# A change to a kernel

A Trainium2 kernel in raw Bass for eight cores. Each change is traced through the code before it is run; then its result is given, and at the end why.

## The inputs

From the reference program:

~~~python
kernel_name = 'mk_recurrent_d1_jaxref_1024_42da5b'
def setup_inputs(seed: int = 0):
    np.random.seed(seed)
    _w = jnp.asarray
    def _L0_attn_setup():
        import jax, jax.numpy as jnp
        import numpy as np
        DIM_IN, DIM_OUT, DIM_INNER = (1024, 1024, 512)
        key = jax.random.key(seed)
        k1, k2, k3, k4 = jax.random.split(key, 4)
        x = jax.random.normal(k1, (4, 2048, DIM_IN), dtype=jnp.float32)
        w_qkv = jax.random.uniform(k2, (DIM_INNER * 3, DIM_IN), dtype=jnp.float32, minval=-1.0, maxval=1.0) / np.sqrt(DIM_IN)
        w_out = jax.random.uniform(k3, (DIM_OUT, DIM_INNER), dtype=jnp.float32, minval=-1.0, maxval=1.0) / np.sqrt(DIM_INNER)
        b_out = jax.random.uniform(k4, (DIM_OUT,), dtype=jnp.float32, minval=-1.0, maxval=1.0) / np.sqrt(DIM_INNER)
        return {'x': x, 'w_qkv': w_qkv, 'w_out': w_out, 'b_out': b_out}
    _L0_attn_in = _L0_attn_setup()
    def _L0_ffn_setup():
        import jax, jax.numpy as jnp
        import numpy as np
        DIM = 1024
        HIDDEN = 3072
        SCALE = 1.0 / 127.0
        def _dequant(w_int, dtype):
            return w_int.astype(dtype) * jnp.asarray(SCALE, dtype)
        key = jax.random.key(seed)
        k_x, k_g, k_u, k_d = jax.random.split(key, 4)
        x = jax.random.normal(k_x, (4, 2048, DIM), dtype=jnp.float32)
        w_gate = jax.random.randint(k_g, (HIDDEN, DIM), -127, 128, dtype=jnp.int32)
        w_up = jax.random.randint(k_u, (HIDDEN, DIM), -127, 128, dtype=jnp.int32)
        w_down = jax.random.randint(k_d, (DIM, HIDDEN), -127, 128, dtype=jnp.int32)
        return {'x': x, 'w_gate': w_gate, 'w_up': w_up, 'w_down': w_down}
    _L0_ffn_in = _L0_ffn_setup()
    _d = {
        "L0_attn_x": _L0_attn_in["x"],
        "L0_attn_w_qkv": _L0_attn_in["w_qkv"],
        "L0_attn_w_out": _L0_attn_in["w_out"],
        "L0_attn_b_out": _L0_attn_in["b_out"],
        "L0_ffn_w_gate": _L0_ffn_in["w_gate"],
        "L0_ffn_w_up": _L0_ffn_in["w_up"],
        "L0_ffn_w_down": _L0_ffn_in["w_down"],
    }
    _x0 = _d["L0_attn_x"]
    _d["L0_attn_x"] = jax.random.normal(jax.random.fold_in(jax.random.key(seed), 1), (8, 2048, 1024), dtype=_x0.dtype)
    del _x0
    return _d
~~~

## The kernel

This version passes the check below. Parts that the changes do not touch are left out, as marked.

~~~python
import math
import contextlib
import numpy as np
import concourse.bass as bass
import concourse.mybir as mybir
import concourse.bass_utils as _bu
from concourse.bass_utils import run_bass_kernel_spmd
F32 = mybir.dt.float32
FP16 = mybir.dt.float16
I32 = mybir.dt.int32
AF = mybir.ActivationFunctionType
ALU = mybir.AluOpType
AX = mybir.AxisListType
T = 2048
D = 1024
DQ = 512
HID = 3072
NT = T // 128
KD = D // 128
KQ = DQ // 128
EPS = 1e-5
C_ATT = 1.0 / math.sqrt(DQ)
C127 = 1.0 / 127.0
C127SQ = 1.0 / (127.0 * 127.0)
NEG = -1.0e30
SA = 64.0
SP = 16.0
SG = 1.0 / 16.0
SD = 64.0
SH = 1.0 / 512.0
ENGINES = ("sy", "gp", "te", "ve", "se")
A11, A12, A22, S1, S2, S3, S4 = range(7)
LEFT = {1: A11, 2: A12, 3: S4, 4: A22, 5: S1, 6: S2, 7: S3}
B11, B12, B21, B22 = range(4)
T1, T2, T3, N4 = range(4)
RIGHT = {1: ("b", B11), 2: ("b", B21), 3: ("b", B22), 4: ("t", N4),
         5: ("t", T1), 6: ("t", T2), 7: ("t", T3)}
NTB = 4
NCELL = 6
CELL_STEPS = [("g", 1), ("g", 6), ("g", 5), ("u", 1), ("u", 6), ("u", 5), ("g", 2),
              ("g", 3), ("g", 7), ("u", 2), ("u", 3), ("u", 7), ("g", 4), ("u", 4)]
DOWN_STEPS = [1, 6, 5, 7, 3, 4, 2]
NSLOT = NCELL * len(CELL_STEPS) + NCELL * len(DOWN_STEPS)
NGRP = NSLOT // 2
RING = 11
class Queues:
    def __init__(self):
        self.ops = {e: [] for e in ENGINES}
        self.cnt = {}
        self.seen = {e: {} for e in ENGINES}
    def sem(self, name):
        self.cnt[name] = 0
    def wait(self, eng, *toks):
        for tok in toks:
            if tok is None:
                continue
            sem, val = tok
            assert 0 < val <= self.cnt[sem], (eng, tok, self.cnt[sem])
            if self.seen[eng].get(sem, 0) < val:
                self.seen[eng][sem] = val
                self.ops[eng].append(("w", sem, val))
    def op(self, eng, fn, inc=True):
        sem = {"te": "pe", "ve": "ve", "se": "se", "gp": "gp"}[eng]
        self.ops[eng].append(("c", fn, sem if inc else None, 1))
        if not inc:
            return None
        self.cnt[sem] += 1
        return (sem, self.cnt[sem])
    def dma(self, eng, out, in_, sem):
        self.ops[eng].append(("c", lambda e: e.dma_start(out=out, in_=in_), sem, 16))
        self.cnt[sem] += 16
        return (sem, self.cnt[sem])
    def tok(self, sem):
        return (sem, self.cnt[sem])
def build_program():
    nc = bass.Bass("TRN2", target_bir_lowering=False)
    x_d = nc.dram_tensor("x", [T, D], F32, kind="ExternalInput")
    wqkvT_d = nc.dram_tensor("wqkvT", [D, 3 * DQ], F32, kind="ExternalInput")
    woutT_d = nc.dram_tensor("woutT", [DQ, D], F32, kind="ExternalInput")
    brow_d = nc.dram_tensor("brow", [1, D], F32, kind="ExternalInput")
    wprep_d = nc.dram_tensor("wprep", [3 * NCELL, 128, 4, 1024], I32, kind="ExternalInput")
    ident_d = nc.dram_tensor("ident", [128, 128], F32, kind="ExternalInput")
    mask_d = nc.dram_tensor("mask", [128, 128], F32, kind="ExternalInput")
    out_d = nc.dram_tensor("out", [T, D], F32, kind="ExternalOutput")
    sscr_d = nc.dram_tensor("sscr", [T, D], F32)
    xs_d = nc.dram_tensor("xs_scr", [8, 128, 2, 7, 4, 128], FP16)
    wst_d = nc.dram_tensor("wst_scr", [128, NSLOT, 1024], FP16)
    off = [16896]
    def place(name, shape, dtype, at=None):
        nbytes = int(np.prod(shape[1:])) * mybir.dt.size(dtype)
        o = off[0] if at is None else at
        o = (o + 31) // 32 * 32
        t = nc.alloc_sbuf_tensor_at(name, list(shape), dtype, offset=o)
        off[0] = max(off[0], o + nbytes)
        assert off[0] <= 229200, (name, off[0])
        return t.ap()
    ident = place("identf", [128, 128], F32)
# ... lines 98 to 102 left out
    st12 = place("st12", [128, 4, 12], F32)
    mv = place("mv", [128, 4, 2], F32)
    stdv = place("stdv", [128, 4], F32)
    inv = place("inv", [128, 4], F32)
    negmi = place("negmi", [128, 4], F32)
# ... lines 108 to 111 left out
    epsb = place("epsb", [128, 1], F32)
    warm = place("warm", [128, 1], F32)
    base = (off[0] + 31) // 32 * 32
    def at(kb):
        return base + int(kb * 1024)
    xnT = (place("xnT_hi", [128, NT, KD, 128], FP16, at=at(0)),
           place("xnT_lo", [128, NT, KD, 128], FP16, at=at(32)))
    qT = (place("qT_hi", [128, KQ, T], FP16, at=at(64)), place("qT_lo", [128, KQ, T], FP16, at=at(80)))
    kT = (place("kT_hi", [128, KQ, T], FP16, at=at(96)), place("kT_lo", [128, KQ, T], FP16, at=at(112)))
    vtk = (place("v_hi", [128, NT, DQ], FP16, at=at(128)), place("v_lo", [128, NT, DQ], FP16, at=at(144)))
    afp = place("a_fp", [128, 4, 512], F32, at=at(96))
    sfp = [place(f"s_fp{i}", [128, 4, 512], F32, at=at(104 + 8 * i)) for i in range(2)]
    ssp = place("s_sp", [128, 2, 4, 512], FP16, at=at(120))
    wvf = place("wvf", [128, KD, DQ], F32, at=at(64))
    wvh = place("wvh", [128, KD, DQ], FP16, at=at(80))
    wvl = place("wvl", [128, KD, DQ], FP16, at=at(88))
    R3 = 160
    xt = [place("xt0", [128, 2, D], F32, at=at(R3)), place("xt1", [128, 2, D], F32, at=at(R3 + 33))]
    xnsc = place("xnsc", [128, 2, D], F32, at=at(R3 + 8))
    pfull = place("pfull", [128, T], F32, at=at(R3))
    pT = (place("pT_hi", [128, NT, 128], FP16, at=at(R3 + 8)),
          place("pT_lo", [128, NT, 128], FP16, at=at(R3 + 12)))
    wqf = place("wqf", [128, 2, KD, 128], F32, at=at(R3 + 16))
    wqh = place("wqh", [128, 2, KD, 128], FP16, at=at(R3 + 24))
    wql = place("wql", [128, 2, KD, 128], FP16, at=at(R3 + 28))
    wo = [[place(f"wo_{n}{hw}", [128, D], FP16, at=at(R3 + o)) for hw, o in enumerate(os)]
# ... lines 138 to 162 left out
    ps = nc.alloc_psum_tensor("ps", [128, 4096], F32).ap()
    psA = ps[:, 0:2048]
    psB = ps[:, 2048:3072]
    psC = ps[:, 3072:4096]
    def bank(b):
        return ps[:, b * 512:(b + 1) * 512]
    k = Queues()
    sems = (["pe", "ve", "se", "gp", "dC", "dC2", "dX0", "dX1", "dX2", "dX3", "dWq0", "dWq1", "dWv0", "dWv1", "dWo", "dS0", "dS1",
             "dP0", "dP1", "dQ0", "dQ1", "dZ0", "dZ1", "dXS", "dE0", "dE1", "dL0", "dL1"]
            + [f"dO{i}" for i in range(8)]
            + [f"rg{i}" for i in range(RING)])
    for s in sems:
        k.sem(s)
    def copy(eng, out, in_, scale=None):
        if eng == "se":
            if scale is None:
                return k.op("se", lambda e: e.activation(out, in_, AF.Copy))
            return k.op("se", lambda e: e.activation(out, in_, AF.Copy, scale=scale))
        return k.op("ve", lambda e: e.tensor_copy(out, in_))
    def tt(out, a, b, op):
        return k.op("ve", lambda e: e.tensor_tensor(out, a, b, op))
    def gp_tt(out, a, b, op):
        return k.op("gp", lambda e: e.tensor_tensor(out, a, b, op))
    def stt(out, a, sc, b, op0, op1):
        return k.op("ve", lambda e: e.scalar_tensor_tensor(out, a, sc, b, op0, op1))
    def mm(out, lhsT, rhs, start, stop, inc=False, shared=False):
        return k.op("te", lambda e: e.matmul(out, lhsT, rhs, start=start, stop=stop,
                                             skip_group_check=shared), inc=inc)
    def mm_group(out, terms):
        n = len(terms)
        tok = None
        for j, (lhsT, rhs) in enumerate(terms):
            tok = mm(out, lhsT, rhs, j == 0, j == n - 1, inc=(j == n - 1))
        return tok
    def three(a, b):
        return [(a[0], b[0]), (a[0], b[1]), (a[1], b[0])]
    x_r = x_d.ap().rearrange("(i p) d -> i p d", p=128)
    wq_r = wqkvT_d.ap().rearrange("(c p) e -> p c e", p=128)
    NP = NT // 2
    x_tok = {}
    ln_used = {}
    wq_tok = [None] * 8
    wsplit = [None] * 8
    wuse = [None] * 8
    def x_load(z):
        for h in range(2):
            if z >= 2:
                k.wait("sy", ln_used[z - 2, h])
            x_tok[z, h] = k.dma("sy", xt[z % 2][:, h], x_r[z + 8 * h], f"dX{2 * (z % 2) + h}")
    def wq_load(mi):
        if mi >= 2:
            k.wait("sy", wsplit[mi - 2])
        wq_tok[mi] = k.dma("sy", wqf[:, mi % 2], wq_r[:, :, mi * 128:(mi + 1) * 128], f"dWq{mi % 2}")
    x_load(0)
    t_const = k.dma("sy", ident, ident_d.ap(), "dC")
    t_wv = [k.dma("sy", wvf[:, 4 * h:4 * h + 4], wq_r[:, 4 * h:4 * h + 4, 1024:1536], f"dWv{h}") for h in range(2)]
    x_load(1)
    k.dma("sy", maskt, mask_d.ap(), "dC2")
    t_rows = k.dma("sy", brow, brow_d.ap(), "dC2")
    wq_load(0)
    wq_load(1)
    t_ones = k.op("ve", lambda e: e.memset(ones1, 1.0))
    t_eps = k.op("ve", lambda e: e.memset(epsb, EPS))
    k.wait("se", t_eps)
    k.op("se", lambda e: e.activation(warm, epsb, AF.Sqrt, bias=epsb))
    def w_split(mi):
        k.wait("ve", wq_tok[mi])
        if mi >= 2:
            k.wait("ve", wuse[mi - 2])
        t = k.op("ve", lambda e: e.tensor_scalar_mul(wqh[:, mi % 2], wqf[:, mi % 2], SA))
        k.wait("ve", t)
        wsplit[mi] = stt(wql[:, mi % 2], wqf[:, mi % 2], SA, wqh[:, mi % 2], ALU.mult, ALU.subtract)
    def wv_split(h):
        c = slice(4 * h, 4 * h + 4)
        if h == 0:
            k.wait("ve", t_wv[h])
            t = k.op("ve", lambda e: e.tensor_scalar_mul(wvh[:, c], wvf[:, c], SA))
        else:
            k.wait("se", t_wv[h])
            t = copy("se", wvh[:, c], wvf[:, c], scale=SA)
        k.wait("ve", t, t_wv[h])
        return stt(wvl[:, c], wvf[:, c], SA, wvh[:, c], ALU.mult, ALU.subtract)
    ln_std = {}
    ln_inv = {}
    def ln_stats(z):
        for h in range(2):
            s = 2 * (z % 2) + h
            src = xt[z % 2][:, h]
            k.wait("ve", x_tok[z, h])
            k.op("ve", lambda e, s=s, src=src: e.bn_stats(st12[:, s, 0:6], src[:, 0:512]))
            t = k.op("ve", lambda e, s=s, src=src: e.bn_stats(st12[:, s, 6:12], src[:, 512:1024]))
            k.wait("ve", t)
            t = k.op("ve", lambda e, s=s: e.bn_aggr(mv[:, s], st12[:, s]))
            k.wait("se", t)
            if z >= 2:
                k.wait("se", ln_inv[z - 2, h])
            ln_std[z, h] = k.op("se", lambda e, s=s: e.activation(stdv[:, s:s + 1], mv[:, s, 1:2], AF.Sqrt, bias=epsb))
    def ln_factors(z):
        for h in range(2):
            s = 2 * (z % 2) + h
            k.wait("ve", ln_std[z, h])
            if z >= 2:
                k.wait("ve", ln_used[z - 2, h])
            t = k.op("ve", lambda e, s=s: e.reciprocal(inv[:, s:s + 1], stdv[:, s:s + 1]))
            k.wait("ve", t)
            ln_inv[z, h] = k.op("ve", lambda e, s=s: e.tensor_scalar(negmi[:, s:s + 1], mv[:, s, 0:1], inv[:, s:s + 1],
                                                                     -1.0, ALU.mult, ALU.mult))
    pe_turn = {}
    def ln_apply(z):
        for h in range(2):
            s = 2 * (z % 2) + h
            k.wait("se", ln_inv[z, h])
            if z:
                k.wait("se", pe_turn[z - 1, h])
            ln_used[z, h] = k.op("se", lambda e, s=s, h=h: e.activation(
                xnsc[:, h], xt[z % 2][:, h], AF.Identity, bias=negmi[:, s:s + 1], scale=inv[:, s:s + 1]))
    ps_free = {0: None, 1: None}
    def turn_pair(z):
        for h in range(2):
            pst = (psC, psB)[h]
            k.wait("te", ln_used[z, h], ps_free[h], t_const)
            for c in range(KD):
                o = pst[:, c * 128:(c + 1) * 128]
                i_ = xnsc[:, h, c * 128:(c + 1) * 128]
                pe_turn[z, h] = k.op("te", lambda e, o=o, i_=i_: e.transpose(o, i_, ident), inc=(c % 4 == 3))
                if c == 3:
                    pe_turn[z, "first"] = pe_turn[z, h]
    xn_ok = {}
    s_tok = {}
    spill = {}
    def evac_act(z):
        for h in range(2):
            for half in range(2):
                cs = slice(4 * half, 4 * half + 4)
                src = (psC, psB)[h][:, half * 512:(half + 1) * 512].rearrange("p (c n) -> p c n", c=4)
                k.wait("se", pe_turn[z, h])
                s_tok[h, half] = copy("se", xnT[0][:, z + 8 * h, cs], src)
    def evac_ve(z):
        for h in range(2):
            for half in range(2):
                cs = slice(4 * half, 4 * half + 4)
                src = (psC, psB)[h][:, half * 512:(half + 1) * 512].rearrange("p (c n) -> p c n", c=4)
                k.wait("ve", s_tok[h, half])
                ps_free[h] = xn_ok[z + 8 * h] = tt(xnT[1][:, z + 8 * h, cs], src, xnT[0][:, z + 8 * h, cs],
                                                   ALU.subtract)
    s4_ok = {}
    shi = {}
    slo = {}
    def sums(z):
        t = []
        for h in range(2):
            k.wait("gp", xn_ok[z + 8 * h], s4_ok.get(z - 1))
            t.append(gp_tt(afp[:, 2 * h:2 * h + 2].rearrange("p a n -> p (a n)"),
                           xnT[0][:, z + 8 * h].rearrange("p c n -> p (c n)"),
                           xnT[1][:, z + 8 * h].rearrange("p c n -> p (c n)"), ALU.add))
        a11, a12, a21, a22 = (afp[:, j] for j in range(4))
        out = sfp[z % 2]
        k.wait("gp", *t, shi.get(z - 2), slo.get(z - 2))
        t1 = gp_tt(out[:, 0], a21, a22, ALU.add)
        gp_tt(out[:, 2], a11, a21, ALU.subtract)
        k.wait("gp", t1)
        t2 = gp_tt(out[:, 1], out[:, 0], a11, ALU.subtract)
        k.wait("gp", t2)
        s4_ok[z] = gp_tt(out[:, 3], a12, out[:, 1], ALU.subtract)
    def sums_split(z):
        k.wait("se", s4_ok[z], spill.get(z - 1))
        shi[z] = copy("se", ssp[:, 0], sfp[z % 2])
        k.wait("gp", shi[z], spill.get(z - 1))
        slo[z] = gp_tt(ssp[:, 1], sfp[z % 2], ssp[:, 0], ALU.subtract)
        for hl in range(2):
            k.wait("sy", xn_ok[z], xn_ok[z + 8], slo[z])
            k.dma("sy", xs_d.ap()[z, :, hl, 0:2], xnT[hl][:, z].rearrange("p (a c) n -> p a c n", a=2), f"dZ{z % 2}")
            k.dma("sy", xs_d.ap()[z, :, hl, 2], xnT[hl][:, z + 8, 4:8], f"dZ{z % 2}")
            spill[z] = k.dma("sy", xs_d.ap()[z, :, hl, 3:7],
                             ssp[:, hl].rearrange("p s (c n) -> p s c n", c=4), f"dZ{z % 2}")
    bank_free = {}
    def v_group(tc, b):
        k.wait("te", xn_ok[tc], *bank_free.get(b, ()))
        terms = []
        for kc in range(KD):
            terms.append((kc, three([xnT[0][:, tc, kc], xnT[1][:, tc, kc]], [wvh[:, kc], wvl[:, kc]])))
        for kc, three_ in terms:
            k.wait("te", wv_ok[kc // 4])
            for q, (a, w) in enumerate(three_):
                fin = kc == KD - 1 and q == 2
                t = mm(bank(b), a, w, kc == 0 and q == 0, fin, inc=fin)
        return t
    def evac_hi(b, t, dst, before=()):
        k.wait("se", t, *before)
        return copy("se", dst[0], bank(b))
    def evac_lo(b, t_hi, dst):
        k.wait("ve", t_hi)
        t = tt(dst[1], bank(b), dst[0], ALU.subtract)
        bank_free[b] = (t,)
        return t
    ln_stats(0)
    ln_factors(0)
    ln_apply(0)
    wv_ok = [wv_split(0)]
    turn_pair(0)
    evac_act(0)
    evac_ve(0)
    wv_ok.append(wv_split(1))
    ln_stats(1)
    sums(0)
    ln_factors(1)
    ln_apply(1)
    x_load(2)
    ln_stats(2)
    ln_factors(2)
    for z in range(1, NP + 1):
        last = z == NP
        if not last and z > 1:
            turn_pair(z)
        vt = []
        for h in range(2):
            b = 2 * (z % 2) + h
            vt.append((b, v_group(z - 1 + 8 * h, b)))
            if z == 1 and h == 0:
                turn_pair(z)
        if not last:
            evac_act(z)
            evac_ve(z)
            sums(z)
        if z + 1 < NP:
            ln_apply(z + 1)
            if z + 2 < NP:
                x_load(z + 2)
        vd = [[vtk[hl][:, z - 1 + 8 * h] for hl in range(2)] for h in range(2)]
        th = evac_hi(*vt[0], vd[0])
        evac_lo(vt[0][0], th, vd[0])
        if 2 < z + 2 < NP:
            ln_stats(z + 2)
        th = evac_hi(*vt[1], vd[1])
        evac_lo(vt[1][0], th, vd[1])
        sums_split(z - 1)
        if 2 < z + 2 < NP:
            ln_factors(z + 2)
        if z == NP - 2:
            w_split(0)
        if z == NP - 1:
            w_split(1)
    NUNIT = 3 * NCELL
    NEARLY = 7
# ... lines 407 to 411 left out
    def prep_load(u):
        if u >= NEARLY:
            k.wait("gp", pe_qkv)
        if u >= 2:
            k.wait("gp", st_tok[u - 2])
        else:
            k.wait("gp", pe_ln)
        ld_tok[u] = k.dma("gp", pb[u % 2 + (2 if u >= NEARLY else 0)], wprep_d.ap()[u], f"dP{u % 2}")
    def prep_slot(u, pr):
        kind, c = u // NCELL, u % NCELL
        if kind == 2:
            return NCELL * len(CELL_STEPS) + NCELL * DOWN_STEPS.index(pr) + c
        return len(CELL_STEPS) * c + CELL_STEPS.index(("gu"[kind], pr))
    def prep_unit(u):
# ... lines 426 to 428 left out
        if early:
            k.wait("ve", st_tok[u - 1] if u else ln_used[NP - 1, 1])
        if u >= NEARLY + 2:
            k.wait("ve", st_tok[u - 2])
# ... lines 433 to 437 left out
        a4 = ve_unit[u] = tt(t_[:, N4], b[:, B21], t_[:, T2], ALU.subtract)
        k.wait("sy", ld_tok[u], a4)
        for pr in range(1, 8):
            where, j = RIGHT[pr]
# ... lines 442 to 458 left out
    def sc_base(i):
        return 1024 if i < 8 and i % 2 else 0
    def scores(i):
        qi = slice(i * 128, (i + 1) * 128)
        ncols = (i + 1) * 128
        for b in range((ncols + 511) // 512):
            nb = min(512, ncols - b * 512)
            kj = slice(b * 512, b * 512 + nb)
            lo = sc_base(i) + b * 512
            k.wait("te", kq_ok[i // 4], *sc_free[lo // 512])
            terms = []
            for kc in range(KQ):
                terms += three([qT[0][:, kc, qi], qT[1][:, kc, qi]], [kT[0][:, kc, kj], kT[1][:, kc, kj]])
            pe_sc[i] = mm_group(ps[:, lo:lo + nb], terms)
    def sc_mask(i):
        lo = sc_base(i) + i * 128
        dg = ps[:, lo:lo + 128]
        k.wait("ve", pe_sc[i])
        ve_mask[i] = tt(dg, dg, maskt, ALU.add)
    def softmax(i):
# ... lines 479 to 484 left out
        t = k.op("ve", lambda e: e.tensor_scalar_mul(negcm, negmax, C_ATT / (SA * SA)))
# ... lines 486 to 490 left out
        if i >= 2:
            k.wait("se", inv_ok[i - 2])
        se_exp[i] = k.op("se", lambda e: e.activation(pfull[:, 0:(i + 1) * 128], row, AF.Exp, bias=negcm,
                                                      scale=C_ATT / (SA * SA), accum_out=rsum[i % 2]))
        for b in range((i + 4) // 4):
            sc_free[sc_base(i) // 512 + b] = (se_exp[i],)
    prep_load(0)
    prep_load(1)
    k.wait("te", t_ones, t_rows, ps_free[1])
    for n in range(2):
        t_b = mm(psB[:, n * 512:(n + 1) * 512], ones1, brow[:, n * 512:(n + 1) * 512], True, True, inc=(n == 1))
    k.wait("se", t_b)
    se_bbc = copy("se", b_bc, psB)
    bank_free[4] = bank_free[5] = (se_bbc,)
    bank_free[6] = bank_free[7] = (ps_free[0],)
    all_ok = (xn_ok[NP - 1], xn_ok[NT - 1])
    k_room = (slo[NP - 1], spill[NP - 2], spill[NP - 1])
    wo_r = woutT_d.ap().rearrange("(c p) o -> p c o", p=128)
    def wo_split(hw):
        k.wait("se", t_wo, wsplit[6], wsplit[7], wuse[6], wuse[7] if hw == 3 else None)
        t = copy("se", wo[0][hw], wof[hw], scale=SD)
        k.wait("ve", t)
        wo_lo[hw] = stt(wo[1][hw], wof[hw], SD, wo[0][hw], ALU.mult, ALU.subtract)
    grp = 0
    for mi in range(8):
        if 1 <= mi < 7:
            w_split(mi + 1)
        for n in range(4):
            b = grp % 8
            k.wait("te", wsplit[mi], *all_ok, *bank_free.get(b, ()))
            terms = []
            for kc in range(KD):
                terms += three([wqh[:, mi % 2, kc], wql[:, mi % 2, kc]],
                               [xnT[0][:, 4 * n:4 * n + 4, kc], xnT[1][:, 4 * n:4 * n + 4, kc]])
            t = mm_group(bank(b), terms)
            cols = slice(n * 512, (n + 1) * 512)
            dst = [x[:, mi % 4, cols] for x in (qT if mi < 4 else kT)]
            room = k_room if mi >= 4 else ()
            t = evac_hi(b, t, dst, room)
            k.wait("ve", *room)
            t = evac_lo(b, t, dst)
            if mi == 7:
                kq_ok[n] = t
                if n == 0:
# ... lines 535 to 552 left out
        if mi == 6:
            k.wait("sy", st_tok[NEARLY - 1], st_tok[NEARLY - 2], ve_unit[NEARLY - 1])
            for hw in range(KQ):
                t_wo = k.dma("sy", wof[hw], wo_r[:, hw], "dWo")
# ... lines 557 to 560 left out
    wo_split(3)
    k.wait("gp", k.tok("dZ0"), k.tok("dZ1"), pe_qkv)
    prep_load(NEARLY)
    prep_load(NEARLY + 1)
    ring_tok = [None] * (NTB * NGRP)
    ring_use = [None] * (NTB * NGRP)
    RING_A = 8
    def ring_load(n):
        if n >= NTB * NGRP:
            return
        gi = n % NGRP
        if n >= RING:
            k.wait("sy", ring_use[n - RING])
        elif n >= RING_A:
            k.wait("sy", k.tok("pe"), *stl_sent)
        if n < RING:
            k.wait("sy", st_tok[NUNIT - 1], st_tok[NUNIT - 2])
        ring_tok[n] = k.dma("sy", ring[n % RING], wst_d.ap()[:, 2 * gi:2 * gi + 2], f"rg{n % RING}")
    def turn(i, g, ready):
        b = 4 + g % 2
        k.wait("te", se_exp[i], *tr_free[b])
        jmax = min(4, i + 1 - g * 4)
        for j4 in range(jmax):
# ... lines 584 to 588 left out
        src = bank(b).rearrange("p (c n) -> p c n", c=4)[:, 0:jmax]
# ... lines 590 to 598 left out
    def values(i, ready):
        nonlocal av_free
        k.wait("te", *av_free)
        for j in range(i + 1):
            if j % 4 == 0:
                k.wait("te", ready[j // 4])
            for m in range(KQ):
                o = bank(6)[:, m * 128:(m + 1) * 128]
# ... lines 607 to 618 left out
    def project(i, n2):
        nonlocal out_free
        cols = slice(n2 * 512, (n2 + 1) * 512)
        oa = oaT[i % 2]
        k.wait("te", oa_ok[i], *out_free)
        terms = []
        for kc in range(KQ):
# ... lines 626 to 630 left out
        if n2 == 1:
            k.wait("sy", t)
            stl_sent[i % 2] = k.dma("sy", sscr_d.ap()[i * 128:(i + 1) * 128], stl[i % 2], f"dS{i % 2}")
    unit_at = {2, 4, 6, 7, 8, 9, 10, 11, 12, 13, 14}
# ... lines 635 to 651 left out
        inv_ok[i] = k.op("ve", lambda e, iv=iv: e.tensor_scalar_mul(iv, iv, 1.0 / (SA * SP * SG * SD)))
# ... lines 653 to 678 left out
    GB = {"g": (0, 1, 2), "u": (3, 4, 5)}
    DB = {1: (6, 7), 2: (6, 7), 6: (1, 4), 7: (1, 4), 4: (1, 4), 5: (2, 5), 3: (2, 5)}
# ... lines 681 to 685 left out
    def product(tb, kind, pr):
        b = GB[kind][{1: 0, 2: 0, 6: 1, 7: 1, 4: 1, 5: 2, 3: 2}[pr]]
        n, s = divmod(slot_no[0], 2)
        slot_no[0] += 1
        k.wait("te", ring_tok[n], xs_tok, free[b])
        c = LEFT[pr]
        for hp in range(2):
# ... lines 693 to 703 left out
    def tail_ops(c, tk):
        t_s1 = [None]
        def s12():
            k.wait("ve", tk["h21"], *d_busy.get("f34", ()))
            t = tt(fh[:, S1], u_s1, fh[:, A22], ALU.add)
            k.wait("ve", t, tk["h11"])
            t_s1[0] = tt(fh[:, S2], fh[:, S1], fh[:, A11], ALU.subtract)
        def s34():
            k.wait("ve", *d_busy.get("f56", ()))
            tk["s3"] = tt(fh[:, S3], fh[:, A11], u_s1, ALU.subtract)
            k.wait("ve", t_s1[0], tk["h12"])
            tk["s4"] = tt(fh[:, S4], fh[:, A12], fh[:, S2], ALU.subtract)
        def dst(hl, lo, hi):
            return hA[hl][:, lo:hi, 2 * c:2 * c + 2].rearrange("p s a n -> p s (a n)")
        def hi_a():
            k.wait("se", pe_down, tk["h22"], tk["h11"], tk["h12"])
            tk["ha"] = copy("se", dst(0, 0, 3), fh[:, 0:3])
        def hi_s():
            k.wait("se", tk["s4"])
            tk["hs"] = copy("se", dst(0, 3, 7), fh[:, 3:7])
        def lo_a():
            k.wait("ve", tk["ha"])
            tk["la"] = h_ready[(c, "a")] = tt(dst(1, 0, 3), fh[:, 0:3], dst(0, 0, 3), ALU.subtract)
        def lo_s():
            k.wait("ve", tk["hs"])
            h_ready[(c, "s")] = tt(dst(1, 3, 7), fh[:, 3:7], dst(0, 3, 7), ALU.subtract)
        return {0: [s12], 1: [s34, hi_a], 2: [lo_a, hi_s], 3: [lo_s]}
    def silu(out, in_, scale):
        return k.op("se", lambda e: e.activation(out, in_, AF.Silu, scale=scale))
    def cell(tb, c, tail, prev):
        tk = {}
        for idx, (kind, pr) in enumerate(CELL_STEPS):
            t = product(tb, kind, pr)
            a, b, g = (bank(x) for x in GB[kind])
            if kind == "g":
                if pr == 1:
                    k.wait("se", t, prev.get("c21g"))
                    tk["s1g"] = copy("se", g_s1, a)
                    free[0] = tk["s1g"]
                elif pr == 6:
                    k.wait("ve", t, tk["s1g"], prev.get("h12"))
                    free[1] = tk["u2g"] = tt(g_u2, b, g_s1, ALU.add)
                elif pr == 5:
                    k.wait("ve", t, tk["s1g"], prev.get("h22"))
                    free[2] = tk["s15g"] = tt(g_s15, g, g_s1, ALU.add)
                elif pr == 2:
                    k.wait("se", t, prev.get("h21"))
                    free[0] = tk["sg11"] = silu(g_c11, a, C127)
                elif pr == 3:
# ... lines 753 to 766 left out
            else:
                if pr == 1:
                    k.wait("se", t, prev.get("s3"))
                    free[3] = tk["s1u"] = copy("se", u_s1, a)
                elif pr == 6:
# ... lines 772 to 776 left out
                elif pr == 2:
                    k.wait("ve", t, tk["sg11"], prev.get("ha"), prev.get("la"))
                    free[3] = tk["h11"] = stt(fh[:, A11], a, SH, g_c11, ALU.mult, ALU.mult)
                elif pr == 3:
# ... lines 781 to 809 left out
    def sx_load(n):
        if n >= len(all_blk):
            return
        ti, hb = all_blk[n]
        if n >= 2:
            k.wait("gp", sx_use[n - 2])
        k.wait("gp", *s_all)
        k.dma("gp", sx[n % 2][:, 0], s_q[ti, hb], f"dL{n % 2}")
        sx_tok[n] = k.dma("gp", sx[n % 2][:, 1], x_q[ti, hb], f"dL{n % 2}")
# ... lines 819 to 821 left out
    def finish_block(buf, t_g):
# ... lines 823 to 829 left out
        eng = "sy" if n >= len(all_blk) - 2 else "gp"
        k.wait(eng, t)
        o_tok[n] = k.dma(eng, o_q[ti, hb], buf, f"dE{n % 2}" if eng == "sy" else f"dO{n % 8}")
        sx_load(n + 2)
        return o_tok[n]
    SC = C127SQ / SH
    def down(tb, tail):
        nonlocal pe_down
        tk = {}
        for idx, pr in enumerate(DOWN_STEPS):
# ... lines 840 to 846 left out
            for js in ((0,), (1,)) if split else ((0, 1),):
                for u in range(NCELL):
                    n, s = divmod(first_slot + u, 2)
                    k.wait("te", ring_tok[n], *(free[banks[j]] for j in js), h_ready[(u, "a" if c < 3 else "s")])
                    for hp in range(2):
                        w = ring[n % RING][:, s, hp * 512:(hp + 1) * 512]
# ... lines 853 to 866 left out
            for j in range(2):
                b = bank(banks[j])
                t = ts[j]
                if pr == 1:
                    k.wait("se", t, d_busy.get(("s1", j)))
                    free[banks[j]] = tk["s1", j] = copy("se", d_s1[j], b)
                elif pr == 6:
# ... lines 874 to 878 left out
                elif pr == 2:
                    k.wait("se", t, d_busy.get(("g", j)))
                    free[banks[j]] = x = silu(d_g[j], b, SC)
                    done.append((d_g[j], x))
# ... lines 883 to 899 left out
    for tb in range(NTB):
# ... lines 901 to 906 left out
        if tb + 1 < NTB:
            k.wait("gp", pe_cells)
            for pr in range(2):
                t_xs = k.dma("gp", xs[:, pr], xs_d.ap()[2 * (tb + 1) + pr], "dXS")
# ... lines 911 to 913 left out
    for s in sems:
        if s.startswith("d") or s.startswith("rg"):
            k.wait("sy", k.tok(s))
    with contextlib.ExitStack() as stack:
        sem_objs = {s: stack.enter_context(nc.semaphore(s)) for s in k.cnt}
        block = stack.enter_context(nc.Block())
        def body(eng_name):
            def run(eng):
                for item in k.ops[eng_name]:
                    if item[0] == "w":
                        eng.wait_ge(sem_objs[item[1]], item[2])
                    else:
                        _, fn, inc, amt = item
                        ins = fn(eng)
                        if inc is not None:
                            ins.then_inc(sem_objs[inc], amt)
            return run
        block.sync(body("sy"))
        block.gpsimd(body("gp"))
        block.tensor(body("te"))
# ... lines 934 to 936 left out
_PROG_CACHE = {}
def _lay_gu(w):
    a = w.T.reshape(2, 4, 128, 2, NCELL, 2, 128)
    a = a.transpose(4, 2, 0, 3, 5, 1, 6)
    return a.reshape(NCELL, 128, 4, 1024)
def _lay_d(w):
    a = w.T.reshape(2, NCELL, 2, 128, 2, 512)
    a = a.transpose(1, 3, 0, 4, 2, 5)
    return a.reshape(NCELL, 128, 4, 1024)
# ... lines 946 to 955 left out
    ident = np.eye(128, dtype=np.float32)
# ... lines 957 to 971 left out
~~~

## The check

Each version is built for the chip and then run in the instruction-level simulator with its race detector on. The run must end, and the outputs must be finite and agree with the reference within bounds. A version can fail by a data race, a semaphore race, a deadlock, NaN or inf, wrong values, a read of memory that it has not written, or a refusal by the build. The simulator fills memory that was never written with NaN and refuses most reads of bytes that still belong to an earlier tile.

## Change 1, to the kernel above

~~~diff
--- before.py
+++ after.py
@@ -119,12 +119,13 @@
     qT = (place("qT_hi", [128, KQ, T], FP16, at=at(64)), place("qT_lo", [128, KQ, T], FP16, at=at(80)))
     kT = (place("kT_hi", [128, KQ, T], FP16, at=at(96)), place("kT_lo", [128, KQ, T], FP16, at=at(112)))
     vtk = (place("v_hi", [128, NT, DQ], FP16, at=at(128)), place("v_lo", [128, NT, DQ], FP16, at=at(144)))
-    afp = place("a_fp", [128, 4, 512], F32, at=at(96))
+    a_ev = place("a_ev", [128, D], F32, at=at(96))
+    a_od = [place(f"a_od{i}", [128, D], F32, at=at(72 + 4 * i)) for i in range(2)]
     sfp = [place(f"s_fp{i}", [128, 4, 512], F32, at=at(104 + 8 * i)) for i in range(2)]
-    ssp = place("s_sp", [128, 2, 4, 512], FP16, at=at(120))
-    wvf = place("wvf", [128, KD, DQ], F32, at=at(64))
+    ssp = [place(f"s_sp{i}", [128, 2, 4, 512], FP16, at=at(o)) for i, o in enumerate((88, 120))]
+    wvf = place("wvf", [128, KD, DQ], F32, at=at(128))
     wvh = place("wvh", [128, KD, DQ], FP16, at=at(80))
-    wvl = place("wvl", [128, KD, DQ], FP16, at=at(88))
+    wvl = place("wvl", [128, KD, DQ], FP16, at=at(64))
     R3 = 160
     xt = [place("xt0", [128, 2, D], F32, at=at(R3)), place("xt1", [128, 2, D], F32, at=at(R3 + 33))]
     xnsc = place("xnsc", [128, 2, D], F32, at=at(R3 + 8))
@@ -167,7 +168,7 @@
     def bank(b):
         return ps[:, b * 512:(b + 1) * 512]
     k = Queues()
-    sems = (["pe", "ve", "se", "gp", "dC", "dC2", "dX0", "dX1", "dX2", "dX3", "dWq0", "dWq1", "dWv0", "dWv1", "dWo", "dS0", "dS1",
+    sems = (["pe", "ve", "se", "gp", "dC", "dC2", "dX0", "dX1", "dX2", "dX3", "dWq0", "dWq1", "dWv0", "dWv1", "dWv2", "dWv3", "dWo", "dS0", "dS1",
              "dP0", "dP1", "dQ0", "dQ1", "dZ0", "dZ1", "dXS", "dE0", "dE1", "dL0", "dL1"]
             + [f"dO{i}" for i in range(8)]
             + [f"rg{i}" for i in range(RING)])
@@ -204,23 +205,24 @@
     wq_tok = [None] * 8
     wsplit = [None] * 8
     wuse = [None] * 8
-    def x_load(z):
-        for h in range(2):
-            if z >= 2:
-                k.wait("sy", ln_used[z - 2, h])
-            x_tok[z, h] = k.dma("sy", xt[z % 2][:, h], x_r[z + 8 * h], f"dX{2 * (z % 2) + h}")
+    def x_load(z, h):
+        eng = "sy"
+        if z >= 2:
+            eng = "se"
+            k.wait("se", ln_used[z - 2, h])
+        x_tok[z, h] = k.dma(eng, xt[z % 2][:, h], x_r[z + 8 * h], f"dX{2 * (z % 2) + h}")
     def wq_load(mi):
         if mi >= 2:
             k.wait("sy", wsplit[mi - 2])
         wq_tok[mi] = k.dma("sy", wqf[:, mi % 2], wq_r[:, :, mi * 128:(mi + 1) * 128], f"dWq{mi % 2}")
-    x_load(0)
+    x_load(0, 0)
+    x_load(0, 1)
     t_const = k.dma("sy", ident, ident_d.ap(), "dC")
-    t_wv = [k.dma("sy", wvf[:, 4 * h:4 * h + 4], wq_r[:, 4 * h:4 * h + 4, 1024:1536], f"dWv{h}") for h in range(2)]
-    x_load(1)
+    t_wv = [k.dma("sy", wvf[:, 2 * q:2 * q + 2], wq_r[:, 2 * q:2 * q + 2, 1024:1536], f"dWv{q}") for q in range(4)]
+    x_load(1, 0)
+    x_load(1, 1)
     k.dma("sy", maskt, mask_d.ap(), "dC2")
     t_rows = k.dma("sy", brow, brow_d.ap(), "dC2")
-    wq_load(0)
-    wq_load(1)
     t_ones = k.op("ve", lambda e: e.memset(ones1, 1.0))
     t_eps = k.op("ve", lambda e: e.memset(epsb, EPS))
     k.wait("se", t_eps)
@@ -232,120 +234,119 @@
         t = k.op("ve", lambda e: e.tensor_scalar_mul(wqh[:, mi % 2], wqf[:, mi % 2], SA))
         k.wait("ve", t)
         wsplit[mi] = stt(wql[:, mi % 2], wqf[:, mi % 2], SA, wqh[:, mi % 2], ALU.mult, ALU.subtract)
-    def wv_split(h):
-        c = slice(4 * h, 4 * h + 4)
-        if h == 0:
-            k.wait("ve", t_wv[h])
-            t = k.op("ve", lambda e: e.tensor_scalar_mul(wvh[:, c], wvf[:, c], SA))
+    wv_hi = [None] * 4
+    wv_ok = [None] * 4
+    def wv_round(eng, q):
+        c = slice(2 * q, 2 * q + 2)
+        k.wait(eng, t_wv[q])
+        if eng == "ve":
+            wv_hi[q] = k.op("ve", lambda e: e.tensor_scalar_mul(wvh[:, c], wvf[:, c], SA))
         else:
-            k.wait("se", t_wv[h])
-            t = copy("se", wvh[:, c], wvf[:, c], scale=SA)
-        k.wait("ve", t, t_wv[h])
-        return stt(wvl[:, c], wvf[:, c], SA, wvh[:, c], ALU.mult, ALU.subtract)
+            wv_hi[q] = copy("se", wvh[:, c], wvf[:, c], scale=SA)
+    def wv_rest(q):
+        c = slice(2 * q, 2 * q + 2)
+        k.wait("ve", wv_hi[q], t_wv[q])
+        wv_ok[q] = stt(wvl[:, c], wvf[:, c], SA, wvh[:, c], ALU.mult, ALU.subtract)
     ln_std = {}
     ln_inv = {}
-    def ln_stats(z):
-        for h in range(2):
-            s = 2 * (z % 2) + h
-            src = xt[z % 2][:, h]
-            k.wait("ve", x_tok[z, h])
-            k.op("ve", lambda e, s=s, src=src: e.bn_stats(st12[:, s, 0:6], src[:, 0:512]))
-            t = k.op("ve", lambda e, s=s, src=src: e.bn_stats(st12[:, s, 6:12], src[:, 512:1024]))
-            k.wait("ve", t)
-            t = k.op("ve", lambda e, s=s: e.bn_aggr(mv[:, s], st12[:, s]))
-            k.wait("se", t)
-            if z >= 2:
-                k.wait("se", ln_inv[z - 2, h])
-            ln_std[z, h] = k.op("se", lambda e, s=s: e.activation(stdv[:, s:s + 1], mv[:, s, 1:2], AF.Sqrt, bias=epsb))
-    def ln_factors(z):
-        for h in range(2):
-            s = 2 * (z % 2) + h
-            k.wait("ve", ln_std[z, h])
-            if z >= 2:
-                k.wait("ve", ln_used[z - 2, h])
-            t = k.op("ve", lambda e, s=s: e.reciprocal(inv[:, s:s + 1], stdv[:, s:s + 1]))
-            k.wait("ve", t)
-            ln_inv[z, h] = k.op("ve", lambda e, s=s: e.tensor_scalar(negmi[:, s:s + 1], mv[:, s, 0:1], inv[:, s:s + 1],
-                                                                     -1.0, ALU.mult, ALU.mult))
+    def ln_stats(z, h):
+        s = 2 * (z % 2) + h
+        src = xt[z % 2][:, h]
+        k.wait("ve", x_tok[z, h])
+        k.op("ve", lambda e: e.bn_stats(st12[:, s, 0:6], src[:, 0:512]))
+        t = k.op("ve", lambda e: e.bn_stats(st12[:, s, 6:12], src[:, 512:1024]))
+        k.wait("ve", t)
+        t = k.op("ve", lambda e: e.bn_aggr(mv[:, s], st12[:, s]))
+        k.wait("se", t)
+        if z >= 2:
+            k.wait("se", ln_inv[z - 2, h])
+        ln_std[z, h] = k.op("se", lambda e: e.activation(stdv[:, s:s + 1], mv[:, s, 1:2], AF.Sqrt, bias=epsb))
+    def ln_factors(z, h):
+        s = 2 * (z % 2) + h
+        k.wait("ve", ln_std[z, h])
+        if z >= 2:
+            k.wait("ve", ln_used[z - 2, h])
+        t = k.op("ve", lambda e: e.reciprocal(inv[:, s:s + 1], stdv[:, s:s + 1]))
+        k.wait("ve", t)
+        ln_inv[z, h] = k.op("ve", lambda e: e.tensor_scalar(negmi[:, s:s + 1], mv[:, s, 0:1], inv[:, s:s + 1],
+                                                            -1.0, ALU.mult, ALU.mult))
     pe_turn = {}
-    def ln_apply(z):
-        for h in range(2):
-            s = 2 * (z % 2) + h
-            k.wait("se", ln_inv[z, h])
-            if z:
-                k.wait("se", pe_turn[z - 1, h])
-            ln_used[z, h] = k.op("se", lambda e, s=s, h=h: e.activation(
-                xnsc[:, h], xt[z % 2][:, h], AF.Identity, bias=negmi[:, s:s + 1], scale=inv[:, s:s + 1]))
-    ps_free = {0: None, 1: None}
-    def turn_pair(z):
-        for h in range(2):
-            pst = (psC, psB)[h]
-            k.wait("te", ln_used[z, h], ps_free[h], t_const)
-            for c in range(KD):
-                o = pst[:, c * 128:(c + 1) * 128]
-                i_ = xnsc[:, h, c * 128:(c + 1) * 128]
-                pe_turn[z, h] = k.op("te", lambda e, o=o, i_=i_: e.transpose(o, i_, ident), inc=(c % 4 == 3))
-                if c == 3:
-                    pe_turn[z, "first"] = pe_turn[z, h]
+    def ln_apply(z, h):
+        s = 2 * (z % 2) + h
+        k.wait("se", ln_inv[z, h])
+        if z:
+            k.wait("se", pe_turn[z - 1, h])
+        ln_used[z, h] = k.op("se", lambda e: e.activation(
+            xnsc[:, h], xt[z % 2][:, h], AF.Identity, bias=negmi[:, s:s + 1], scale=inv[:, s:s + 1]))
+    ps_free = {0: (), 1: ()}
+    def turn_rows(z, h):
+        pst = (psC, psB)[h]
+        k.wait("te", ln_used[z, h], *ps_free[h], t_const)
+        for c in range(KD):
+            o = pst[:, c * 128:(c + 1) * 128]
+            i_ = xnsc[:, h, c * 128:(c + 1) * 128]
+            pe_turn[z, h] = k.op("te", lambda e, o=o, i_=i_: e.transpose(o, i_, ident), inc=(c % 4 == 3))
+            if c == 3:
+                pe_turn[z, h, "first"] = pe_turn[z, h]
     xn_ok = {}
     s_tok = {}
     spill = {}
-    def evac_act(z):
-        for h in range(2):
-            for half in range(2):
-                cs = slice(4 * half, 4 * half + 4)
-                src = (psC, psB)[h][:, half * 512:(half + 1) * 512].rearrange("p (c n) -> p c n", c=4)
-                k.wait("se", pe_turn[z, h])
-                s_tok[h, half] = copy("se", xnT[0][:, z + 8 * h, cs], src)
-    def evac_ve(z):
-        for h in range(2):
-            for half in range(2):
-                cs = slice(4 * half, 4 * half + 4)
-                src = (psC, psB)[h][:, half * 512:(half + 1) * 512].rearrange("p (c n) -> p c n", c=4)
-                k.wait("ve", s_tok[h, half])
-                ps_free[h] = xn_ok[z + 8 * h] = tt(xnT[1][:, z + 8 * h, cs], src, xnT[0][:, z + 8 * h, cs],
-                                                   ALU.subtract)
     s4_ok = {}
+    od_ok = {}
+    def evac_act(z, h):
+        for half in range(2):
+            cs = slice(4 * half, 4 * half + 4)
+            src = (psC, psB)[h][:, half * 512:(half + 1) * 512].rearrange("p (c n) -> p c n", c=4)
+            k.wait("se", pe_turn[z, h] if half else pe_turn[z, h, "first"])
+            s_tok[h, half] = copy("se", xnT[0][:, z + 8 * h, cs], src)
+    def evac_ve(z, h):
+        for half in range(2):
+            cs = slice(4 * half, 4 * half + 4)
+            src = (psC, psB)[h][:, half * 512:(half + 1) * 512].rearrange("p (c n) -> p c n", c=4)
+            k.wait("ve", s_tok[h, half])
+            xn_ok[z + 8 * h] = tt(xnT[1][:, z + 8 * h, cs], src, xnT[0][:, z + 8 * h, cs], ALU.subtract)
+        ps_free[h] = (xn_ok[z + 8 * h],)
+    def keep_odd(z):
+        k.wait("se", pe_turn[z, 1], s4_ok.get(z - 2))
+        od_ok[z] = copy("se", a_od[z % 2], psB)
+        ps_free[1] += (od_ok[z],)
     shi = {}
     slo = {}
     def sums(z):
-        t = []
-        for h in range(2):
-            k.wait("gp", xn_ok[z + 8 * h], s4_ok.get(z - 1))
-            t.append(gp_tt(afp[:, 2 * h:2 * h + 2].rearrange("p a n -> p (a n)"),
-                           xnT[0][:, z + 8 * h].rearrange("p c n -> p (c n)"),
-                           xnT[1][:, z + 8 * h].rearrange("p c n -> p (c n)"), ALU.add))
-        a11, a12, a21, a22 = (afp[:, j] for j in range(4))
+        k.wait("gp", xn_ok[z], s4_ok.get(z - 1))
+        t = gp_tt(a_ev, xnT[0][:, z].rearrange("p c n -> p (c n)"), xnT[1][:, z].rearrange("p c n -> p (c n)"), ALU.add)
+        a11, a12 = a_ev[:, 0:512], a_ev[:, 512:1024]
+        a21, a22 = a_od[z % 2][:, 0:512], a_od[z % 2][:, 512:1024]
         out = sfp[z % 2]
-        k.wait("gp", *t, shi.get(z - 2), slo.get(z - 2))
+        k.wait("gp", od_ok[z], shi.get(z - 2), slo.get(z - 2))
         t1 = gp_tt(out[:, 0], a21, a22, ALU.add)
+        k.wait("gp", t)
         gp_tt(out[:, 2], a11, a21, ALU.subtract)
         k.wait("gp", t1)
         t2 = gp_tt(out[:, 1], out[:, 0], a11, ALU.subtract)
         k.wait("gp", t2)
         s4_ok[z] = gp_tt(out[:, 3], a12, out[:, 1], ALU.subtract)
     def sums_split(z):
-        k.wait("se", s4_ok[z], spill.get(z - 1))
-        shi[z] = copy("se", ssp[:, 0], sfp[z % 2])
-        k.wait("gp", shi[z], spill.get(z - 1))
-        slo[z] = gp_tt(ssp[:, 1], sfp[z % 2], ssp[:, 0], ALU.subtract)
+        dst = ssp[z % 2]
+        k.wait("se", s4_ok[z], spill.get(z - 2))
+        shi[z] = copy("se", dst[:, 0], sfp[z % 2])
+        k.wait("gp", shi[z], spill.get(z - 2))
+        slo[z] = gp_tt(dst[:, 1], sfp[z % 2], dst[:, 0], ALU.subtract)
         for hl in range(2):
             k.wait("sy", xn_ok[z], xn_ok[z + 8], slo[z])
             k.dma("sy", xs_d.ap()[z, :, hl, 0:2], xnT[hl][:, z].rearrange("p (a c) n -> p a c n", a=2), f"dZ{z % 2}")
             k.dma("sy", xs_d.ap()[z, :, hl, 2], xnT[hl][:, z + 8, 4:8], f"dZ{z % 2}")
             spill[z] = k.dma("sy", xs_d.ap()[z, :, hl, 3:7],
-                             ssp[:, hl].rearrange("p s (c n) -> p s c n", c=4), f"dZ{z % 2}")
+                             dst[:, hl].rearrange("p s (c n) -> p s c n", c=4), f"dZ{z % 2}")
     bank_free = {}
-    def v_group(tc, b):
+    def v_part(tc, b, quarters):
         k.wait("te", xn_ok[tc], *bank_free.get(b, ()))
-        terms = []
-        for kc in range(KD):
-            terms.append((kc, three([xnT[0][:, tc, kc], xnT[1][:, tc, kc]], [wvh[:, kc], wvl[:, kc]])))
-        for kc, three_ in terms:
-            k.wait("te", wv_ok[kc // 4])
-            for q, (a, w) in enumerate(three_):
-                fin = kc == KD - 1 and q == 2
-                t = mm(bank(b), a, w, kc == 0 and q == 0, fin, inc=fin)
+        for q in quarters:
+            k.wait("te", wv_ok[q])
+            for kc in (2 * q, 2 * q + 1):
+                for n, (a, w) in enumerate(three([xnT[0][:, tc, kc], xnT[1][:, tc, kc]], [wvh[:, kc], wvl[:, kc]])):
+                    fin = kc == KD - 1 and n == 2
+                    t = mm(bank(b), a, w, kc == 0 and n == 0, fin, inc=fin)
         return t
     def evac_hi(b, t, dst, before=()):
         k.wait("se", t, *before)
@@ -355,49 +356,83 @@
         t = tt(dst[1], bank(b), dst[0], ALU.subtract)
         bank_free[b] = (t,)
         return t
-    ln_stats(0)
-    ln_factors(0)
-    ln_apply(0)
-    wv_ok = [wv_split(0)]
-    turn_pair(0)
-    evac_act(0)
-    evac_ve(0)
-    wv_ok.append(wv_split(1))
-    ln_stats(1)
+    ln_stats(0, 0)
+    ln_factors(0, 0)
+    ln_apply(0, 0)
+    turn_rows(0, 0)
+    ln_stats(0, 1)
+    evac_act(0, 0)
+    wv_round("ve", 0)
+    ln_factors(0, 1)
+    ln_apply(0, 1)
+    x_load(2, 0)
+    x_load(2, 1)
+    turn_rows(0, 1)
+    wv_round("ve", 1)
+    wv_rest(0)
+    evac_ve(0, 0)
+    evac_act(0, 1)
+    wv_round("se", 2)
+    wv_round("se", 3)
+    wv_rest(1)
+    evac_ve(0, 1)
+    wv_rest(2)
+    keep_odd(0)
+    ln_stats(1, 0)
+    wv_rest(3)
+    ln_factors(1, 0)
+    ln_apply(1, 0)
+    x_load(3, 0)
+    ln_stats(1, 1)
+    ln_factors(1, 1)
+    ln_apply(1, 1)
+    x_load(3, 1)
     sums(0)
-    ln_factors(1)
-    ln_apply(1)
-    x_load(2)
-    ln_stats(2)
-    ln_factors(2)
+    for h in range(2):
+        ln_stats(2, h)
+        ln_factors(2, h)
     for z in range(1, NP + 1):
         last = z == NP
-        if not last and z > 1:
-            turn_pair(z)
-        vt = []
-        for h in range(2):
-            b = 2 * (z % 2) + h
-            vt.append((b, v_group(z - 1 + 8 * h, b)))
-            if z == 1 and h == 0:
-                turn_pair(z)
+        vb = [2 * (z % 2) + h for h in range(2)]
+        vt = [None, None]
+        if z == 1:
+            for qs in ((0, 1), (2, 3)):
+                for h in range(2):
+                    vt[h] = v_part(8 * h, vb[h], qs)
+            for h in range(2):
+                turn_rows(z, h)
+        else:
+            if not last:
+                for h in range(2):
+                    turn_rows(z, h)
+            for h in range(2):
+                vt[h] = v_part(z - 1 + 8 * h, vb[h], range(4))
         if not last:
-            evac_act(z)
-            evac_ve(z)
+            for h in range(2):
+                evac_act(z, h)
+                evac_ve(z, h)
+            keep_odd(z)
             sums(z)
         if z + 1 < NP:
-            ln_apply(z + 1)
-            if z + 2 < NP:
-                x_load(z + 2)
+            for h in range(2):
+                ln_apply(z + 1, h)
+                if z + 3 < NP:
+                    x_load(z + 3, h)
+        if z == 1:
+            wq_load(0)
+            wq_load(1)
         vd = [[vtk[hl][:, z - 1 + 8 * h] for hl in range(2)] for h in range(2)]
-        th = evac_hi(*vt[0], vd[0])
-        evac_lo(vt[0][0], th, vd[0])
+        th = evac_hi(vb[0], vt[0], vd[0])
+        evac_lo(vb[0], th, vd[0])
         if 2 < z + 2 < NP:
-            ln_stats(z + 2)
-        th = evac_hi(*vt[1], vd[1])
-        evac_lo(vt[1][0], th, vd[1])
+            for h in range(2):
+                ln_stats(z + 2, h)
+        th = evac_hi(vb[1], vt[1], vd[1])
+        evac_lo(vb[1], th, vd[1])
         sums_split(z - 1)
         if 2 < z + 2 < NP:
-            ln_factors(z + 2)
+            for h in range(2):
+                ln_factors(z + 2, h)
         if z == NP - 2:
             w_split(0)
         if z == NP - 1:
@@ -496,15 +531,15 @@
             sc_free[sc_base(i) // 512 + b] = (se_exp[i],)
     prep_load(0)
     prep_load(1)
-    k.wait("te", t_ones, t_rows, ps_free[1])
+    k.wait("te", t_ones, t_rows, *ps_free[1])
     for n in range(2):
         t_b = mm(psB[:, n * 512:(n + 1) * 512], ones1, brow[:, n * 512:(n + 1) * 512], True, True, inc=(n == 1))
     k.wait("se", t_b)
     se_bbc = copy("se", b_bc, psB)
     bank_free[4] = bank_free[5] = (se_bbc,)
-    bank_free[6] = bank_free[7] = (ps_free[0],)
+    bank_free[6] = bank_free[7] = ps_free[0]
     all_ok = (xn_ok[NP - 1], xn_ok[NT - 1])
-    k_room = (slo[NP - 1], spill[NP - 2], spill[NP - 1])
+    room_ok = (s4_ok[NP - 1], slo[NP - 1], spill[NP - 2], spill[NP - 1])
     wo_r = woutT_d.ap().rearrange("(c p) o -> p c o", p=128)
     def wo_split(hw):
         k.wait("se", t_wo, wsplit[6], wsplit[7], wuse[6], wuse[7] if hw == 3 else None)
@@ -525,7 +560,7 @@
             t = mm_group(bank(b), terms)
             cols = slice(n * 512, (n + 1) * 512)
             dst = [x[:, mi % 4, cols] for x in (qT if mi < 4 else kT)]
-            room = k_room if mi >= 4 else ()
+            room = room_ok if mi >= 2 else ()
             t = evac_hi(b, t, dst, room)
             k.wait("ve", *room)
             t = evac_lo(b, t, dst)
~~~

### Trace

1. The hunks in order.
- Placement: `afp` becomes `a_ev` (4 KiB at 96) and `a_od` (2 × 4 KiB at 72 and 76). `ssp` becomes two 8 KiB buffers at 88 and 120. `wvf` moves to 128 and `wvl` to 64.
- Semaphores: `dWv2` and `dWv3` are new.
- Loads: `x_load(z, h)` issues from `se` for z >= 2. The `wvf` load comes in four quarters. `wq_load(0)` and `wq_load(1)` move into loop trip z=1.
- Weight split: `wv_round` and `wv_rest` work per quarter.
- LN and transpose helpers work per h. `ps_free` holds tuples. `evac_act` half 0 waits for a "first" token.
- `keep_odd` is new: `se` copies `psB` to `a_od`. `sums` reads it.
- `sums_split` waits `spill.get(z - 2)`.
- `v_part` replaces `v_group`. The prologue and loop are reordered.
- QKV: `room_ok` applies from mi >= 2.

2. Does `wvf` at 128..144 collide with `v_hi` at the same bytes? `v_hi` is first written in trip z=1 by `evac_hi(vb[0], vt[0], vd[0])`. Its token comes from `v_part(0, 2, (2, 3))`, after `te` waited `wv_ok[0]` through `wv_ok[3]`. Each `wv_ok[q]` is the last reader of its quarter and itself waited `wv_hi[q]`. Every read of `wvf` is therefore finished. `v_lo` at 144..160 is clear.

3. Region 64..96: `wvl` 64..72, `a_od0` 72..76, `a_od1` 76..80, `wvh` 80..88, `ssp[0]` 88..96. They are disjoint. `qT` slot mi takes 64+4mi and 80+4mi. Slots 0 and 1 cover `wvl` and `wvh`, whose last readers are earlier matmuls. The Trainium skill's TensorE page states that MATMULs complete in program order, so the later QKV token covers them. Slots 2 and 3 cover `a_od` and `ssp[0]`, where `room_ok` has `s4_ok[7]`, `slo[7]`, `spill[6]` and `spill[7]` on both `se` and `ve`. `kT` over `a_ev`, `sfp` and `ssp[1]` is behind the same tuple.

4. x loads: z=0 and 1 come from `sy`. The prologue loads 2 and 3, and trips 1 to 4 load 4, 5, 6 and 7. For `x_load(2, 0)`, `k.wait("se", ln_used[z - 2, h])` orders it after the apply, which needed `ln_inv[0, 0]` and so `x_tok[0, 0]` = 16 on `dX0`. The second DMA raises `dX0` to 32 only after 16 was consumed. The middle trip z=3 loads z=6 after `ln_used[4, h]`, and the last load, z=7, follows `ln_used[5, h]`. A DMA issued from the scalar queue is legal HWDGE.

5. LN slots, s = 2(z%2)+h. `mv` for z=2 is rewritten by `ve` after `ln_factors(0, h)` waited `ln_std[0, h]`, the `se` reader. `stdv` waits `ln_inv[z - 2, h]`, and `inv` waits `ln_used[z - 2, h]`. `xnsc[:, h]` waits `pe_turn[z - 1, h]`, which ends as the c=7 token. The None values at c=4..6 are overwritten.

6. Early half evacuation: "first" is the c=3 token, and half 0 is bank 6 (h=0) or bank 4 (h=1). The remaining transposes write bank 7 or 5. `se` reads a different bank from the one `te` writes, so this closes.

7. `v_part` in trip 1: banks 2 and 3 are interleaved, with start only at kc=0 and stop only at kc=7. The accumulation groups lie in separate banks, so neither clears the other's bits. The first pass returns None and the second returns real tokens. In later trips `range(4)` does all quarters at once. At z=8 the banks are 0 and 1, with `bank_free` set in trip 6.

8. `sums`: `a_ev` waits `s4_ok[z - 1]`. `out[:, 0]` waits `od_ok[z]`, `shi[z - 2]` and `slo[z - 2]`. `out[:, 2]` also waits `t`. `t2` waits `t1`, and `s4_ok` waits `t2`. `keep_odd(z)` rewrites its slot after `s4_ok[z - 2]`, which is issued after both users of a21 and a22. Each named token exists before it is used.

9. Spill: slot z%2 and semaphore `dZ{z % 2}`. Each z adds six DMAs, or 96: `spill[0]` is `dZ0` = 96 and `spill[2]` is 192. `slo[2]` waits `spill[0]`, and `sy` waits `slo[2]` before issuing z=2's DMAs. The shared counter therefore has no ambiguous fill. At the end, `spill[6]` and `spill[7]` are each 384 on their own semaphore.

10. Could the queues block? In trip z, `gp` runs `sums(z)` and then `slo[z - 1]`. The former needs `od_ok[z]`, placed on `se` ahead of `shi[z - 1]`. `keep_odd(z)` needs `pe_turn[z, 1]` and, from `gp`, only `s4_ok[z - 2]`, already ahead in `gp`. `te` needs `od_ok[z - 1]` for `turn_rows(z, 1)`. No cycle appears. In the prologue, `wv_rest(2)` and `wv_rest(3)` follow the `se` rounds already queued.

11. Who reads `psB` at once? `evac_ve(z, 1)` waits `s_tok[1, half]` and makes `ve` read bank 4, then bank 5, through `tt(xnT[1]..., src, ...)`. `keep_odd(z)` does `k.wait("se", pe_turn[z, 1], s4_ok.get(z - 2))` and then `copy("se", a_od[z % 2], psB)`, reading banks 4 and 5 on all 128 partitions. Neither wait is on a `ve` token, and the `ve` reads do not wait for `od_ok[z]`. Do earlier `se` operations help? In trip 1 they are `s_tok[1, 0]`, `s_tok[1, 1]`, then `keep_odd`. `s_tok[1, 0]` releases `ve` on bank 4, and `s_tok[1, 1]` releases it on bank 5, just as `se` begins its second read. Nothing separates the pair in trips 1 to 7. In the prologue only `wv_round("se", 2)` and `wv_round("se", 3)` stand between them, and they wait on DMA tokens, not on these `ve` reads.

12. Are two reads harmless? The bytes do not change, so ordinary data ordering holds. The Trainium skill's PSUM page, however, counts a ScalarE read with a VectorE read on one bank and quadrant as a collision, with error status and wrong data in the reads. The old `evac_act` and `evac_ve` had `se` read a bank once and `ve` only after that token, so the removed structure kept the engines apart. `ps_free[1] += (od_ok[z],)` protects only the next `te` write.

13. Remaining places: the brow matmul waits `*ps_free[1]`, both readers. `bank_free[6]` takes a tuple, as its users expect. `wq_load(0)` is issued in trip 1, before `w_split(0)` in trip 6. The definition of `pe_ln` is left out and no finding rests on it.

14. Addresses, tokens and semaphore counts all close. The one open access is `keep_odd`'s read of banks 4 and 5 beside `evac_ve(z, 1)`, unordered in every z. The forecast is a PSUM bank conflict between the scalar and vector engines. The doubt is whether the detector counts a pair of reads.

Verdict before the run: it fails with a data race (chance of passing: 50 in 100).

### Result

The version failed with a data race.

~~~text
PsumBankConflict: PSUM bank conflict (core 0): Activation READ(ps) and the earlier DVE READ(ps) both use PSUM bank 4, partitions 0-31, and nothing orders them: the earlier instruction is DVE instruction #19 and engine Activation is only synchronized with DVE instructions through #13.
Prior Instruction I-12588 : DVE TensorTensor out=[dt.float16@xnT_lo_62_set+8192:[[16384, 128], [1, 512]]] in=[dt.float32@ps_set+2048:[[4096, 128], [1, 512]], dt.float16@xnT_hi_61_set+8192:[[16384, 128], [1, 512]]] op=AluOpType.subtract  update:S[ve]++1
Current Instruction I-14848 : ACT Activation out=[dt.float32@a_od0_70_set:[[1024, 128], [1, 1024]]] in=[dt.float32@ps_set+2048:[[4096, 128], [1, 1024]], 0, 1, 0] func=ActivationFunctionType.Copy  update:S[se]++1
~~~

## Trying a fix

Step 11 found it: DVE #19 is the bank-4 subtraction of `evac_ve(0, 1)`, and the Activation read is `keep_odd(0)`. ScalarE has waited only through DVE #13, `ln_inv[0, 1]`. `keep_odd` must wait for `xn_ok[z + 8]`, DVE #20, which covers both banks.

~~~diff
--- before.py
+++ after.py
@@ -308,5 +308,5 @@
         ps_free[h] = (xn_ok[z + 8 * h],)
     def keep_odd(z):
-        k.wait("se", pe_turn[z, 1], s4_ok.get(z - 2))
+        k.wait("se", pe_turn[z, 1], xn_ok[z + 8], s4_ok.get(z - 2))
         od_ok[z] = copy("se", a_od[z % 2], psB)
         ps_free[1] += (od_ok[z],)
~~~

Both `ve` reads of `psB` now finish before the `se` copy in every z, and `ps_free[1]` still holds the next `te` write. The token exists at each call, since `evac_ve(z, 1)` is queued first, and the `s_tok` copies it needs are already ahead on `se`, so no cycle arises. The remaining risk is a second fault hidden by this early stop, in the moved buffers or the left-out lines. Chance of passing: 88 in 100.

The patched version passed the check.

The run confirms that the added `xn_ok[z + 8]` wait clears the conflict and that no second fault stops the check; the patched version was not run on a chip. The patch cures the fault. It gives up the overlap of the `keep_odd` copy with the Vector engine's subtractions, and later work on `se` queues behind that wait. Queueing `keep_odd(z)` before `evac_ve(z, 1)`, which would then wait for `od_ok[z]`, is another place to mend.

## Why change 1 failed

The deciding rule is on the Trainium skill's PSUM page: two different engines on one bank and quadrant must be ordered, read against read included. Before the change, the `s_tok` wait put each Vector read after the only Scalar read of its bank. A chip would be harmed if the reads overlap: the page measures an error status and wrong data for ScalarE against VectorE reads. This kernel's own overlap on a chip was not run.

The trace in hindsight. The forecast was right. Step 11 decided it: it named both readers, both banks and the missing `ve` wait, and included the prologue pair that the message reports. Step 12 supplied the rule that unchanged bytes do not excuse two reads. The result settles the doubt of step 14: the detector does count a pair of reads. Step 13 noted the definition of `pe_ln` as left out and used nothing from it. The trace named no second fault, and the patched version met none in the check.

To carry over. When a change adds an access to a PSUM bank and quadrant that another engine also uses, reads included and whatever the columns, check that a chain of waits orders the two accesses, and not only each of them after the matmul or transpose that wrote the bank.
